# A change to a kernel

A Trainium2 kernel in raw Bass. Each change is traced through the code before it is run; then its result is given, and at the end why.

## The inputs

From the reference program:

~~~python
kernel_name = 'mk_xattn_ffn_d4_seqx_r4_92dd27'
~~~

The reference program's inputs, by name, type and shape:

~~~text
x: float32 [2, 1024, 256]
ctx_768: float32 [2, 77, 192]
mask_BxS2_bf1: bool [2, 77]
mask_BxS_bf1: bool [2, 1024]
L0_xattn_Wq: float32 [256, 512]
L0_xattn_Wk: float32 [192, 512]
L0_xattn_Wv: float32 [192, 512]
L0_xattn_Wo: float32 [512, 256]
L0_xattn_bo: float32 [256]
L0_ffn_gate_weight: float32 [32, 256]
L0_ffn_gate_bias: float32 [32]
L0_ffn_w_gate: float32 [32, 256, 128]
L0_ffn_w_up: float32 [32, 256, 128]
L0_ffn_w_down: float32 [32, 128, 256]
L0_ffn_shared_w_gate: float32 [256, 128]
L0_ffn_shared_w_up: float32 [256, 128]
L0_ffn_shared_w_down: float32 [128, 256]
L0_ffn_anchor_w_gate: float32 [16, 256, 64]
L0_ffn_anchor_w_up: float32 [16, 256, 64]
L0_ffn_anchor_w_down: float32 [16, 64, 256]
L1_xattn_Wq: float32 [256, 256]
L1_xattn_Wk: float32 [192, 256]
L1_xattn_Wv: float32 [192, 256]
L1_xattn_Wo: float32 [256, 256]
L1_ffn_w_q: float32 [256, 2048]
L1_ffn_bn_gamma: float32 [2048]
L1_ffn_bn_beta: float32 [2048]
L1_ffn_keys: float32 [8, 64, 2, 128]
L1_ffn_down_embed: float32 [4096, 256]
L1_ffn_up_embed: float32 [4096, 256]
L2_xattn_Wq: float32 [256, 128]
L2_xattn_Wk: float32 [192, 128]
L2_xattn_Wv: float32 [192, 256]
L2_xattn_W_film_in: float32 [256, 512]
L2_xattn_b_film_in: float32 [512]
L2_xattn_W_film_out: float32 [256, 512]
L2_xattn_b_film_out: float32 [512]
L2_xattn_g_norm_in: float32 [256]
L2_xattn_b_norm_in: float32 [256]
L2_xattn_g_norm_out: float32 [256]
L2_xattn_b_norm_out: float32 [256]
L2_xattn_g_ffn: float32 [256]
L2_xattn_b_ffn: float32 [256]
L2_xattn_W1: float32 [256, 1024]
L2_xattn_b1: float32 [1024]
L2_xattn_W2: float32 [1024, 256]
L2_xattn_b2: float32 [256]
L2_xattn_log_dt: float32 [256]
L2_xattn_A_re: float32 [256, 64]
L2_xattn_A_im: float32 [256, 64]
L2_xattn_C_re: float32 [256, 64]
L2_xattn_C_im: float32 [256, 64]
L2_xattn_D_skip: float32 [256]
L2_xattn_mod_gate: float32 []
L2_ffn_W1: float32 [1024, 256]
L2_ffn_b1: float32 [1024]
L2_ffn_W2: float32 [256, 1024]
L2_ffn_b2: float32 [256]
L3_xattn_Wq: float32 [256, 256]
L3_xattn_bq: float32 [256]
L3_xattn_Wk: float32 [192, 256]
L3_xattn_bk: float32 [256]
L3_xattn_Wv: float32 [192, 256]
L3_xattn_bv: float32 [256]
L3_ffn_ln_gamma: float32 [256]
L3_ffn_ln_beta: float32 [256]
L3_ffn_fc1_q: int32 [256, 1024]
L3_ffn_fc1_scales: float32 [2, 1024]
L3_ffn_fc1_bias: float32 [1024]
L3_ffn_fc2_q: int32 [1024, 256]
L3_ffn_fc2_scales: float32 [8, 256]
L3_ffn_fc2_bias: float32 [256]
~~~

## The kernel

This version passes the check below. Parts that the changes do not touch are left out, as marked.

~~~python
import numpy as np
import math
from contextlib import ExitStack
import concourse.bass as bass
from concourse import mybir
ALU = mybir.AluOpType
ACT = mybir.ActivationFunctionType
AX = mybir.AxisListType
F32 = mybir.dt.float32
BF16 = mybir.dt.bfloat16
I32 = mybir.dt.int32
U32 = mybir.dt.uint32
U8 = mybir.dt.uint8
F16 = mybir.dt.float16
T = 2048
NT = 16
B = 2
D = 256
S2 = 77
# ... lines 20 to 22 left out
SIZE = 53208
# ... lines 24 to 31 left out
        self.e, self.own, self.n, self.last = e, own, {}, None
# ... lines 33 to 36 left out
        self.last = (h, base + self.n[h.name, base])
    def prev(self):
        if self.last:
            self.e.wait_ge(*self.last)
class Arena:
    def __init__(self, mem, at=0):
        self.mem, self.at, self.peak = mem, at, at
    def get(self, *shape, dt=F32, parts=128):
        n = 1
        for s in shape:
            n *= s
        w = n if dt in (F32, I32, U32) else (n + 1) // 2 if dt in (BF16, F16) else (n + 3) // 4
        w = (w + 7) // 8 * 8
        a = self.mem[0:parts, self.at:self.at + w]
        self.at += w
        self.peak = max(self.peak, self.at)
        assert self.at <= SIZE, (self.at, SIZE)
        if dt != F32:
            a = a.bitcast(dt)
        a = a[:, 0:n]
        if len(shape) > 1:
            names = "abcdef"[:len(shape)]
            a = a.rearrange(f"p ({' '.join(names)}) -> p {' '.join(names)}",
                            **{c: s for c, s in zip(names, shape)})
        return a
class Kit:
    def __init__(self, nc, ctx, d, out):
        self.nc, self.ctx, self.d, self.out = nc, ctx, d, out
        self.mem = ctx.enter_context(nc.sbuf_tensor("mem", [128, SIZE], F32))
        self.PS = ctx.enter_context(nc.psum_tensor("PS", [128, 8, 512], F32))
# ... lines 67 to 71 left out
        ar = self.ar = Arena(self.mem)
        self.X = ar.get(NT, D)
        self.HT = ar.get(2, T)
        self.ident = ar.get(128)
        self.ones = ar.get(128)
        self.ctxT = ar.get(2, 2 * S2, parts=96)
        self.st6 = ar.get(NT, 6)
        self.mv = ar.get(NT, 2)
        self.rstd = ar.get(NT)
        self.m8 = ar.get(B * S2, dt=U8, parts=1)
        self.base = ar.at
    def kept(self, **totals):
        return {name: self.new(n) for name, n in totals.items()}
    def sigs(self, **totals):
        self.idle += self.used
        self.used = []
        got = self.kept(**totals)
        self.used = [sig.h for sig in got.values()]
        return got
# ... lines 91 to 110 left out
def bc(ap, axis, shape):
    return ap.unsqueeze(axis).to_broadcast(list(shape))
def mm(e, out, lhsT, rhs, start, stop):
    return e.matmul(out, lhsT, rhs, start=start, stop=stop, skip_group_check=True)
def every(row):
    return row.partition_broadcast(128).rearrange("p a n -> p (a n)")
def rows(a, p=128):
    return a.rearrange("(c p) n -> p c n", p=p)
# ... lines 119 to 122 left out
def either(sa, sv, i):
    return (sv if i % 2 else sa)(i // 2 + 1)
# ... lines 125 to 133 left out
    v(e.tensor_scalar(k.rstd[:, sl], k.mv[:, sl, 1], 1e-5, None, ALU.add), s["var"])
# ... lines 135 to 141 left out
def ln_tile(k, e, dst, src, t, n=D):
    return e.tensor_scalar(dst[:, 0:n], src[:, t, 0:n], k.mv[:, t, 0:1], k.rstd[:, t:t + 1], ALU.subtract, ALU.mult)
# ... lines 144 to 157 left out
TURN_SIGS = dict(tr=16, ht_a=8, ht_v=8)
LN_SIGS = dict(hn=16, **TURN_SIGS)
# ... lines 160 to 166 left out
        v(ln_tile(k, e, Hb[:, t % 4, :], src, t, n), s["hn"])
# ... lines 168 to 194 left out
        v(e.tensor_tensor(hb, hb, bc(vec[:, 1, :], 1, (128, 4, D)), ALU.add), s["af"])
# ... lines 196 to 211 left out
def wait_ht(e, s, *tiles):
    for t in tiles:
        e.wait_ge(*either(s["ht_a"], s["ht_v"], t))
def start(k, ew):
    d = k.d
    s = k.g0 = k.kept(x_in=16 * 7, ones=1)
    def sp(e):
# ... lines 219 to 228 left out
    return dict(sp=sp, dve=dve)
def chunks(H):
    W = H * S2
    return [(c, min(128, W - 128 * c)) for c in range((W + 127) // 128)]
def mask_row_dve(k, e, v, mrow, done):
    e.wait_ge(*k.g0["x_in"](16 * 7))
    v.prev()
    v(e.tensor_copy(mrow[:, :, 0:S2], k.m8.rearrange("p (b k) -> p b k", b=B)))
    v.prev()
    v(e.tensor_scalar(mrow[:, :, 0:S2], mrow[:, :, 0:S2], -1.0, -NEG, ALU.add, ALU.mult))
    for h in range(1, 4):
        v.prev()
        v(e.tensor_copy(mrow[:, :, h * S2:(h + 1) * S2], mrow[:, :, 0:S2]), done if h == 3 else None)
class Attention:
    def __init__(self, k, H, M, scale, Z):
        self.k, self.H, self.M, self.scale, self.Z = k, H, M, scale, Z
        ar = k.ar
        W = H * S2
        self.groups = [(g, min(4, H - 4 * g)) for g in range((H + 3) // 4)]
        self.CH = chunks(H)
        self.parts = [self.CH[q:q + 4] for q in range(0, len(self.CH), 4)]
# ... lines 250 to 264 left out
    def pe(self, e, ln, ready):
        k, s, PS, HT = self.k, self.s, self.k.PS, self.k.HT
# ... lines 267 to 309 left out
        s, PS, X = self.s, self.k.PS, self.k.X
# ... lines 311 to 344 left out
        s, PS = self.s, self.k.PS
# ... lines 346 to 364 left out
class HeadWeights:
    def __init__(self, k, L, H, hd, masked, bo):
        self.k, self.L, self.H, self.hd, self.masked, self.bo = k, L, H, hd, masked, bo
        ar = k.ar
        self.G, self.NG = 128 // hd, H * hd // 128
        G, NG = self.G, self.NG
        self.CH = chunks(H)
        self.WK = ar.get(2, H * hd, parts=96)
        self.WV = ar.get(2, H * hd, parts=96)
        self.WQ = ar.get(NG, D)
        self.WO = ar.get(NG, D)
        self.bor = ar.get(D, parts=1) if bo else None
        self.hm = ar.get(G)
        self.KB = ar.get(NG, 2, G, S2)
# ... lines 379 to 381 left out
        self.M = ar.get(2, 2, H * S2)
        self.Z = ar.get(len(self.CH), 2, D)
        self.mrow = ar.get(B, 4 * S2, parts=1) if masked else None
        self.unit = ar.get(128, parts=1)
# ... lines 386 to 397 left out
    def block(self, i):
        g, kc, b, h = self.blocks[i]
# ... lines 400 to 407 left out
    def pe(self, e):
        k, s, PS = self.k, self.s, self.k.PS
        NG, NB = self.NG, self.NB
        e.wait_ge(*k.g0["x_in"](16 * 7))
        e.wait_ge(*s["xa_w"](self.NW))
        for i in range(2 * NG):
            g, W = i % NG, (self.WK, self.WV)[i // NG]
# ... lines 415 to 420 left out
        for i in range(NB):
            g, kc, b, h = self.blocks[i]
# ... lines 423 to 444 left out
    def act(self, e, a, z):
        k, s, NB = self.k, self.s, self.NB
        for i in range(a, z):
            e.wait_ge(*s["made"](i + 1))
            if i < NB:
                o, kb = self.block(i)
# ... lines 451 to 488 left out
def xattn_heads(k, L, H, hd, scale, masked, bo, ew=None):
    k.ar.at = k.base
# ... lines 491 to 496 left out
    def sp(e):
# ... lines 498 to 520 left out
            v(ln_tile(k, e, Hb[:, t % 4, :], k.X, t, n), s["hn"])
# ... lines 522 to 527 left out
    return dict(sp=sp, pe=pe, act=act, dve=dve)
NE = 32
NA = 16
TOPK = 6
# ... lines 532 to 541 left out
class ExpertWeights:
    LATE = 12
    def __init__(self, k):
        self.k = k
        self.table = k.nc.dram_tensor("scr_rows", (NTILE * 128, WIDE), F32, kind="Internal").ap()
        self.parts = k.nc.dram_tensor("scr_parts", (T * (TOPK + 1), D), F32, kind="Internal").ap()
        end = Arena(k.mem, SIZE - NE * EXP_W - NA * ANC_W - 768 - WIDE)
        self.at = end.at
# ... lines 550 to 586 left out
        at = ar.at
# ... lines 588 to 590 left out
        ar.at = at
        self.P = ar.get(2, 2, 2 * JC, 32)
        self.T = ar.get(2, 2, 2 * JC, 16)
        self.s = k.more(s4_in=160, s4_angle=1, s4_trig=1, s4_chunk=self.NCH, s4_prod=self.NCH, s4_copied=self.NCH)
        self.s.update(k.kept(s4_out=32 * self.NCH // 4))
# ... lines 596 to 605 left out
        def ts(o, i, s0, s1=None, op0=ALU.mult, op1=None, sig=None):
# ... lines 607 to 739 left out
def moe(k, ew):
    d, ar, X, PS, HT = k.d, k.ar, k.X, k.PS, k.HT
    ar.at = k.base
    xe = ar.get(NT, WIDE)
    CM = ar.get(WIDE)
    tri, dest, iota, icol = CM[:, 0:128], CM[:, 128:240], CM[:, 240:272], CM[:, 272:273]
# ... lines 746 to 770 left out
    ar.at = r1
    Kt = ar.get(32, 2, 4 * JC, parts=32)
    ar.at = r1
# ... lines 774 to 776 left out
    H = ar.get(2, 128)
    hT = ar.get(2, 128)
    ar.at = max(ar.at, r1 + 3072)
# ... lines 780 to 804 left out
    s.update(k.fresh(sent=16 * TOPK * NT, sent_a=16 * NT, **{f"y_out{i}": 16 * len(range(i, NTILE, NY)) for i in range(NY)}))
# ... lines 806 to 813 left out
    def sp(e):
# ... lines 815 to 837 left out
        parts = ew.parts.rearrange("(p t k) n -> p t (k n)", t=NT, k=TOPK + 1)
# ... lines 839 to 892 left out
        at = {}
# ... lines 894 to 992 left out
            v(ln_tile(k, e, xe[:, t, 0:D], X, t), s["hn"])
# ... lines 994 to 1167 left out
    def pool(e, p):
        for g in range(5):
            if g < 4:
                e.wait_ge(*s["sh_g"](g + 1))
                e.wait_ge(*s["sh_u"](g + 1))
                if g >= 2:
                    e.wait_ge(*s["sh_y"](2 * (g - 1)))
                p(e.tensor_tensor(AC[:, g % 2, :], UU, SG, ALU.mult), s["sh_ac"])
            if g:
                for q in range(2):
                    n = 2 * (g - 1) + q
                    e.wait_ge(*s["sh_yc"](n + 1))
                    p(e.tensor_tensor(X[:, 2 * n:2 * n + 2, :], X[:, 2 * n:2 * n + 2, :],
                                      YS[:, n % 2, :].rearrange("p (a n) -> p a n", a=2), ALU.add), s["sh_x"])
        e.wait_ge(*ew.s["cleared"](160))
        e.wait_ge(*s["pos"](1))
        for t in range(NT):
            for i in range(TOPK):
                e.indirect_dma_start(ew.table, bass.IndirectOffsetOnAxis(ap=POS[:, i, t:t + 1], axis=0), xe[:, t, :],
                                     None).then_inc(s["sent"].h, 16)
        e.wait_ge(*s["pos_a"](1))
        for n in range(NTILE):
            if n % 4 == 0 and n // 4 < NT:
                t = n // 4
                e.indirect_dma_start(ew.table, bass.IndirectOffsetOnAxis(ap=POSA[:, t:t + 1], axis=0), xe[:, t, :],
                                     None).then_inc(s["sent_a"].h, 16)
            e.wait_ge(*s["meta"](batch_of[n] + 1))
            e.wait_ge(*s["t_yc"](n + 1))
            e.indirect_dma_start(ew.parts, bass.IndirectOffsetOnAxis(ap=IDX[:, n:n + 1], axis=0), Y[:, n % NY, :], None,
                                 bounds_check=T * (TOPK + 1) - 1, oob_is_err=False).then_inc(s[f"y_out{n % NY}"].h, 16)
    return dict(sp=sp, pe=pe, act=act, dve=dve, pool=pool)
# ... lines 1199 to 1206 stand in the diff
    Wq = ar.get(2, 2048)
    WqT = ar.get(16, D)
    KY = ar.get(16, 64)
# ... lines 1210 to 1212 left out
    DT_ = end.get(2, 4096)
    UP = end.get(32, D)
    iota = end.get(128)
    srow = ar.get(2, D, parts=1)
    mcol = ar.get(2)
    C = ar.get(2, D)
    Gm = ar.get(2, 2048)
# ... lines 1220 to 1228 stand in the diff
        e.dma_start(WqT, rows(d["peer_wqT"])).then_inc(w, 16)
# ... lines 1230 to 1237 stand in the diff
        for t in range(NT):
# ... lines 1239 to 1256 stand in the diff
                e.wait_ge(*s["gm"](i - 3))
            for c in range(2):
                last = mm(e, PS[:, i % 4, :], C[:, c, kc * 128:(kc + 1) * 128], Wq[:, c, q * 512:(q + 1) * 512], c == 0, c == 1)
            last.then_inc(s["gm_p"].h, 1)
        wait_ht(e, s, 12, 13)
        e.wait_ge(*s["gm"](8))
        for q in range(16):
            for c in range(2):
                mm(e, PS[:, 4, q:q + 1], Gm[:, c, q * 128:(q + 1) * 128], k.ones[:, 0:1], q == 0 and c == 0, c == 1)
        for q in range(16):
            for c in range(2):
# ... lines 1268 to 1281 stand in the diff
        e.activation(C, PS[:, 0:2, 0:256], ACT.Copy).then_inc(s["cov_c"].h, 1)
        e.wait_ge(*s["var"](5))
        e.activation(av, av, ACT.Sqrt).then_inc(s["std"].h, 1)
# ... lines 1285 to 1304 stand in the diff
            e.wait_ge(*s["gm_p"](i + 1))
            v(e.tensor_tensor(Gm[:, kc, sl], PS[:, i % 4, :], Wq[:, kc, sl], ALU.mult), s["gm"])
        e.wait_ge(*s["colsum"](1))
        v(e.tensor_scalar(av, PS[:, 4, 0:16], 1.0 / T, 1e-5, ALU.mult, ALU.add), s["var"])
        e.wait_ge(*s["std"](5))
        v(e.reciprocal(av, av))
        v.prev()
        v(e.tensor_tensor(av, av, gam, ALU.mult))
        v.prev()
# ... lines 1314 to 1322 stand in the diff
    GG = ar.get(2, 32, 256)
# ... lines 1324 to 1331 left out
    top = ar.get(8, 8)
# ... lines 1333 to 1344 left out
        return 2 * t + q if t < 2 else 6 + 6 * ((t - 2) // 2) + 2 * (t % 2) + q
# ... lines 1346 to 1360 stand in the diff
            for m in range(3):
                last = e.transpose(PS[:, 0, m * 128:(m + 1) * 128], TRS[:, m, :, :].rearrange("p a b -> p (a b)"), k.ident)
            last.then_inc(s["b0"].h, 1)
        def hidden(g, c2):
            bk = 2 + c2 % 2
# ... lines 1366 to 1409 left out
    def act(e):
# ... lines 1411 to 1421 left out
        def turn(t):
# ... lines 1423 to 1425 left out
            e.activation(IDX[:, t % 4, :, :], PS[:, 0, 0:384].rearrange("p (m n) -> p m n", m=3),
                         ACT.Copy).then_inc(s["b0_copied"].h, 1)
# ... lines 1428 to 1441 left out
        for g in range(7):
# ... lines 1443 to 1448 left out
            exp(2 * g + 3)
# ... lines 1450 to 1456 stand in the diff
            e.wait_ge(*s["b0_copied"](sims_at(t, 1) + 1))
# ... lines 1458 to 1526 left out
        for g in range(8):
# ... lines 1528 to 1538 left out
            xs = X[:, 2 * g:2 * g + 2, :]
            v(e.scalar_tensor_tensor(xs, PS[:, 1, :].rearrange("p (a n) -> p a n", a=2), 1.0 / WS, xs, ALU.mult, ALU.add),
              s["pk_x"])
    def pool(e, p):
        for n in range(NS):
            t, q = divmod(n, 8)
            w = IDX[:, t % 4, 2, q * 16:q * 16 + 16]
# ... lines 1546 to 1553 stand in the diff
            wait_ht(e, ln, t)
        for f in range(8):
            n = 8 * g4 + f
            if n >= 4:
                e.wait_ge(*s["ff_act"](n - 3))
            for c in range(2):
                last = mm(e, PS[:, f % 4, :], W1[:, c, f * 128:(f + 1) * 128], HT[:, c, g4 * 512:(g4 + 1) * 512], c == 0, c == 1)
            last.then_inc(s["ff_up"].h, 1)
    def down(g4):
        u = g4 % 2
        e.wait_ge(*s["ff_act"](8 * (g4 + 1)))
        for q in range(2):
            if g4 >= 2:
                e.wait_ge(*s["ff_add"](2 * (g4 - 2) + q + 1))
            else:
                wait_ht(e, ln, 12 + 2 * u + q)
            for j in range(2):
# ... lines 1571 to 1578 stand in the diff
            up(i)
        if i == 1:
            between()
        if i:
            down(i - 1)
def ffn_act(k, e, s, AT_, b1c, func, after):
    for i in range(5):
        if i < 4:
            if i >= 2:
                e.wait_ge(*s["ff_down"](2 * (i - 1)))
            for f in range(8):
                e.wait_ge(*s["ff_up"](8 * i + f + 1))
                e.activation(AT_[:, i % 2, f, :], k.PS[:, f % 4, :], func, bias=b1c[:, f:f + 1]).then_inc(s["ff_act"].h, 1)
        if i:
            after(i - 1)
def ffn_dve(k, e, s, add):
# ... lines 1595 to 1601 stand in the diff
        top = Arena(k.mem, SIZE - 18400)
        self.q1, self.q2 = top.get(2, 1024), top.get(8, D)
# ... lines 1604 to 1610 stand in the diff
        self.b2b = top.get(D)
        self.idb = top.get(128, dt=BF16)
        self.red, self.ws, self.wi = (top.get(2) for _ in range(3))
        self.WK = top.get(2, D, parts=96)
        self.WV = top.get(2, D, parts=96)
        self.WQ = top.get(2, D)
# ... lines 1617 to 1620 left out
    def load_l2f(self, e):
        d, h = self.k.d, self.s["l2f_w"].h
        e.dma_start(self.Wf[0], rows(d["L2f_W1T"])).then_inc(h, 16)
        e.dma_start(self.Wf[1], rows(d["L2f_W2T"])).then_inc(h, 16)
        e.dma_start(self.b1b, every(d["L2f_b1"])).then_inc(h, 16)
        e.dma_start(self.b2b, every(d["L2f_b2"])).then_inc(h, 16)
    def load_l3x(self, e):
        d, h = self.k.d, self.s["l3x_w"].h
        e.dma_start(self.WK, rows(d["L3_Wk"], 96)).then_inc(h, 16)
        e.dma_start(self.WV, rows(d["L3_Wv"], 96)).then_inc(h, 16)
        e.dma_start(self.WQ, rows(d["L3_WqT"])).then_inc(h, 16)
# ... lines 1632 to 1634 left out
    def load_l3f(self, e):
        d, h = self.k.d, self.s["l3f_w"].h
        e.dma_start(self.q1.bitcast(I32), rows(d["fc1_q"])).then_inc(h, 16)
        e.dma_start(self.q2.bitcast(I32), rows(d["fc2_q"])).then_inc(h, 16)
        for c in range(2):
            e.dma_start(self.sc1[:, c, :], every(d["fc1_scales"][c:c + 1, :])).then_inc(h, 16)
# ... lines 1641 to 1647 stand in the diff
        free()
        e.wait_ge(*self.s["tern_sum"](1))
        mm(e, self.k.PS[:, 0, 0:2], self.k.ones, self.red, True, True).then_inc(self.s["tern_p"].h, 1)
        e.wait_ge(*self.s["tern_w"](1))
# ... lines 1652 to 1678 left out
def l2x(k, tw):
    d, ar, X, PS, HT, ctxT = k.d, k.ar, k.X, k.PS, k.HT, k.ctxT
# ... lines 1681 to 1688 stand in the diff
    dsk = ar.get(D)
    mg = ar.get(1)
    s0 = ar.at
    K128 = ar.get(8, D)
    FF = ar.get(2, 8, 2, 128)
    FI = ar.get(8, 2, 2, 128)
# ... lines 1695 to 1706 stand in the diff
    SS = ar.get(2, W)
    SR = ar.get(2, W)
    EE = ar.get(2, W)
    mx = ar.get(2, 4, 8)
# ... lines 1711 to 1731 stand in the diff
            e.dma_start(o_, every(d["L2_" + n_])).then_inc(w, 16)
        e.dma_start(FB[:, 0:512], d["L2_b_film_in"]).then_inc(w, 16)
# ... lines 1734 to 1740 stand in the diff
        e.wait_ge(*k.kernel_out(128))
        for h in range(2):
# ... lines 1743 to 1777 stand in the diff
            wait_ht(e, s, t)
# ... lines 1779 to 1786 stand in the diff
                scores(t + 1)
            e.wait_ge(*s["sel_mean"](t + 1))
            if t >= 2:
# ... lines 1790 to 1811 stand in the diff
                e.wait_ge(*s["sel_read"](t - 1))
            e.activation(SS[:, t % 2, :], PS[:, t % 2, 0:W], ACT.Copy).then_inc(s["sel_copied"].h, 1)
        copy(0)
        for t in range(NT):
            u = t % 2
            if t + 1 < NT:
                copy(t + 1)
# ... lines 1819 to 1848 stand in the diff
            u = t % 2
# ... lines 1850 to 1876 left out
        for q in range(4):
            bk = 4 * (q % 2)
            xs = X1[:, 4 * q:4 * q + 4, :]
# ... lines 1880 to 1887 left out
            v(e.tensor_tensor(xs, xs, PS[:, bk:bk + 4, 0:256], ALU.mult))
# ... lines 1889 to 1894 stand in the diff
            e.wait_ge(*s["sel_sum"](t + 1))
            p(e.tensor_tensor(E4, E4, bc(sm[:, u, :], 2, (128, 4, S2)), ALU.mult))
            p.prev()
            p(e.tensor_tensor(E4[:, 0:2], E4[:, 0:2], E4[:, 2:4], ALU.add))
            p.prev()
            if t >= 2:
# ... lines 1901 to 1909 stand in the diff
    FK = ar.get(2, 4, 256)
# ... lines 1911 to 1925 left out
    def pe(e):
        e.wait_ge(*wk["l2_k"](64))
# ... lines 1928 to 1940 left out
        for lt in range(8):
# ... lines 1942 to 1944 left out
            for jb in range(2):
                for r in range(2):
                    last = mm(e, PS[:, u, :], FI[:, lt, jb, r, :], Q[:, jb, lt // 2, r, :], jb == 0 and r == 0, jb == 1 and r == 1)
            last.then_inc(s["inv"].h, 1)
            if lt >= 2:
# ... lines 1950 to 1957 stand in the diff
            u = i % 2
# ... lines 1959 to 1961 left out
            e.activation(TC, ri(PS[:, 4 * u + 2:4 * u + 4, :]), ACT.Copy).then_inc(s["spec_hi"].h, 1)
# ... lines 1963 to 2017 left out
    def pool(e, p):
        def gg(o, a_, b_, op, sig=None):
            p.prev()
            p(e.tensor_tensor(o, a_, b_, op), sig)
        for i in range(3):
            jb, b = divmod(i, 2)
            e.wait_ge(*s["prod"](i + 1))
            last = combine(gg, MM[b], Q[:, jb, :, :, b * 256:(b + 1) * 256])
            gg(*last, s["freq"])
        e.wait_ge(*s["freq_last"](1))
        for lt in range(8):
            if lt >= 2:
                e.wait_ge(*s["x_out"](lt - 1))
            p(e.tensor_tensor(tmpb[:, lt % 2], two(X1, lt), bc(dsk, 1, (128, 2, D)), ALU.mult), s["skip"])
    return dict(pe=pe, act=act, dve=dve, pool=pool)
def l2_ffn(k, tw, s0, XT0):
    d, ar, X = k.d, k.ar, k.X
    ar.at = s0
    vec = ar.get(4, D)
# ... lines 2037 to 2043 stand in the diff
    def sp(e):
        w = s["l2n_w"].h
        for i, n_ in enumerate(("g_ffn", "b_ffn", "g_norm_out", "b_norm_out")):
            e.dma_start(vec[:, i, :], every(d["L2_" + n_])).then_inc(w, 16)
# ... lines 2048 to 2054 stand in the diff
        affine_pe(k, e, s, Hb)
# ... lines 2056 to 2062 stand in the diff
            ln_sqrt(k, e, s, 5 + 2 * q, QT4[q])
        affine_act(k, e, s, lambda q: ln_sqrt(k, e, s, q, QT4[q]))
        ffn_act(k, e, s, AT_, b1c, ACT.Gelu, sqrts)
    def dve(e, v):
        affine_dve(k, e, v, s, Hb, XT0, vec, lambda q: ln_stats(k, e, v, s, q, XT0, QT4[q]), s["l2n_w"](128))
        def add(t, ps):
            q = t // 4
            v.prev()
            v(e.tensor_tensor(XT0[:, t:t + 2, :], XT0[:, t:t + 2, :], ps, ALU.add), s["ff_add"])
# ... lines 2072 to 2075 left out
            if q < 2:
                e.wait_ge(*s["tr"](12 + 4 * q))
# ... lines 2078 to 2083 left out
            v.prev()
            v(e.tensor_tensor(X[:, 4 * q:4 * q + 4, :], X[:, 4 * q:4 * q + 4, :], hb, ALU.add))
# ... lines 2086 to 2092 stand in the diff
    Wq, ws = tw.Wq, tw.ws
    Hq = ar.get(2, 4, D)
# ... lines 2095 to 2100 left out
    mx1, inv1, sc1, mx2, inv2, sc2 = (ar.get(NT) for _ in range(6))
# ... lines 2102 to 2125 left out
    def sp(e):
# ... lines 2127 to 2240 left out
    def pool(e, p):
        for t in range(NT):
            e.wait_ge(*s["b_out"](t + 1))
            p(e.tensor_tensor(X[:, t, :], X[:, t, :], Yb[:, t % 2, :], ALU.add), s["b_x"])
    return dict(sp=sp, pe=pe, act=act, dve=dve, pool=pool)
def l3x(k, tw):
    ar, X, PS, ctxT = k.ar, k.X, k.PS, k.ctxT
    ar.at = k.base
    KT = ar.get(2, 2 * S2)
    M = ar.get(2, 2, S2)
# ... lines 2251 to 2265 left out
        for kc in range(2):
# ... lines 2267 to 2291 left out
        v(e.tensor_copy(tw.WQ[:, :, D - 1], tw.bqc), s["wq"])
# ... lines 2293 to 2297 left out
        v(e.tensor_copy(*m_evac(1)), s["ev_v"])
# ... lines 2299 to 2301 left out
    return dict(pe=pe, act=act, dve=dve)
def l3f(k, tw):
    ar, X, out = k.ar, k.X, k.out
    ar.at = k.base
    R = ar.get(NT, D)
    Hb = ar.get(2, 4, D)
    AT_ = ar.get(2, 8, 512)
    s = k.sigs(var=8, std=8, af=4, res=8, y_out=128, **TURN_SIGS, **FFN_SIGS)
    def sp(e):
# ... lines 2311 to 2314 left out
                        X[:, t:t + 2, :]).then_inc(s["y_out"].h, 16)
# ... lines 2316 to 2322 stand in the diff
            ln_sqrt(k, e, s, 2 * q + 1, QT4[q])
        affine_act(k, e, s, pre)
        ffn_act(k, e, s, AT_, tw.b1c, ACT.Silu, lambda q: None)
    def dve(e, v):
# ... lines 2327 to 2332 left out
        def add(t, ps):
            v.prev()
            v(e.scalar_tensor_tensor(R[:, t:t + 2, :], ps, 0.5, R[:, t:t + 2, :], ALU.mult, ALU.add), s["ff_add"])
# ... lines 2336 to 2342 stand in the diff
        ew = ExpertWeights(k)
# ... lines 2344 to 2347 left out
        tw = TopWeights(k)
# ... lines 2349 to 2354 left out
        def _(e):
            first["sp"](e)
            for i, st in enumerate(stages):
                if i:
                    k.barrier(e, "sp")
# ... lines 2360 to 2442 left out
    X = "L2_xattn_"
# ... lines 2444 to 2456 left out
    X = "L3_xattn_"
# ... lines 2458 to 2463 left out
    X = "L3_ffn_"
# ... lines 2465 to 2487 left out
~~~

## The check

Each version is built for the chip and then run in the instruction-level simulator with its race detector on. The run must end, and the outputs must be finite and agree with the reference within bounds. A version can fail by a data race, a semaphore race, a deadlock, NaN or inf, wrong values, a read of memory that it has not written, or a refusal by the build. The simulator fills memory that was never written with NaN and refuses most reads of bytes that still belong to an earlier tile.

## Change 1, to the kernel above

~~~diff
--- before.py
+++ after.py
@@ -1199,8 +1199,6 @@
 def peer(k):
     d, ar, X, PS, HT = k.d, k.ar, k.X, k.PS, k.HT
     ar.at = k.base
-    RW = ar.get(16, 64, parts=1)
-    RW2 = RW.rearrange("p (a s) n -> p a (s n)", a=2)
     Mk = ar.get(2, 1024)
     s1 = ar.at
     Hn = ar.get(NT, D)
@@ -1220,9 +1218,13 @@
     av = ar.get(16)
     bv = ar.get(16)
     KA = ar.get(16, 64)
-    s = k.sigs(pk_w=80, var=5, std=5, gram=1, srow=1, cov=1, cov_c=1, gm_p=8, gm=8, colsum=1, ka=1, mk=2, rw=1,
-               **LN_SIGS)
-    wd = k.kept(pk_d=48)
+    wlast = ar.get(2048)
+    dlast = ar.get(4096)
+    BV = wlast.rearrange("p (q n) -> p q n", q=16)
+    assert ar.at <= SIZE - 2 * 8192 - 128
+    s = k.sigs(pk_w=96, var=5, std=5, gram=1, mcol=1, sum_p=1, srow=1, cov=1, cov_c=1, gm_p=8, gm=8, colsum=1, ka=1, mk=2,
+               wq=1, wqt=1, bv_0=1, **LN_SIGS)
+    wd = k.kept(pk_d=64, pk_dt=1)
     def sp(e):
         w = s["pk_w"].h
         e.dma_start(Wq, rows(d["peer_wq"])).then_inc(w, 16)
@@ -1230,8 +1232,10 @@
         e.dma_start(KY, d["peer_keysT"]).then_inc(w, 16)
         e.dma_start(gam, d["bn_gamma"]).then_inc(w, 16)
         e.dma_start(bet, d["bn_beta"]).then_inc(w, 16)
+        e.dma_start(wlast, every(d["peer_wq"][D - 1:D, :])).then_inc(w, 16)
         w = wd["pk_d"].h
         e.dma_start(DT_, rows(d["downT"])).then_inc(w, 16)
+        e.dma_start(dlast, every(d["downT"][D - 1:D, :])).then_inc(w, 16)
         e.dma_start(UP, rows(d["up_embed"])).then_inc(w, 16)
         e.dma_start(iota, every(d["c_iota"])).then_inc(w, 16)
     def pe(e):
@@ -1239,18 +1243,18 @@
             e.wait_ge(*s["hn"](t + 1))
             turn_tile(k, e, s, Hn[:, t, :], t)
             for kc in range(2):
-                mm(e, PS[:, kc, 0:256], Hn[:, t, kc * 128:(kc + 1) * 128], Hn[:, t, :], t == 0, False)
-            mm(e, PS[0:1, 2, 0:256], k.ones[:, 0:1], Hn[:, t, :], t == 0, t == NT - 1)
-            for kc in range(2):
-                last = mm(e, PS[:, 3, 8 * kc:8 * kc + 1], Hn[:, t, kc * 128:(kc + 1) * 128], k.ones[:, 0:1],
-                          t == 0 and kc == 0, t == NT - 1)
+                last = mm(e, PS[:, kc, 0:256], Hn[:, t, kc * 128:(kc + 1) * 128], Hn[:, t, :], t == 0, False)
         last.then_inc(s["gram"].h, 1)
+        e.wait_ge(*s["mcol"](1))
+        for kc in range(2):
+            last = mm(e, PS[0:1, 2, kc * 128:(kc + 1) * 128], mcol[:, kc:kc + 1], k.ident, True, True)
+        last.then_inc(s["sum_p"].h, 1)
         e.wait_ge(*s["srow"](1))
         for kc in range(2):
             last = mm(e, PS[:, kc, 0:256], srow[:, 1, kc * 128:(kc + 1) * 128], srow[:, 0, :], False, True)
         last.then_inc(s["cov"].h, 1)
         e.wait_ge(*s["cov_c"](1))
-        e.wait_ge(*s["pk_w"](80))
+        e.wait_ge(*s["wq"](1))
         for i in range(8):
             kc, q = divmod(i, 4)
             if i >= 4:
@@ -1268,14 +1272,14 @@
                 last = mm(e, PS[:, 5, q:q + 1], Wq[:, c, q * 128:(q + 1) * 128], mcol[:, c:c + 1], q == 0 and c == 0, c == 1)
         last.then_inc(s["colsum"].h, 1)
         e.wait_ge(*s["ka"](1))
+        e.wait_ge(*s["wqt"](1))
         for kc in range(2):
             for q in range(16):
-                last = mm(e, PS[:, 2 * kc + q // 8, (q % 8) * 64:(q % 8) * 64 + 64], WqT[:, q, kc * 128:(kc + 1) * 128],
-                          KA[:, q, :], True, True)
+                o = PS[:, 2 * kc + q // 8, (q % 8) * 64:(q % 8) * 64 + 64]
+                last = mm(e, o, WqT[:, q, kc * 128:(kc + 1) * 128], KA[:, q, :], True, kc == 0)
+                if kc:
+                    last = mm(e, o, BV[:, q, :], KY[:, q, :], False, True)
             last.then_inc(s["mk"].h, 1)
-        for q in range(16):
-            last = mm(e, PS[0:1, 4 + q // 8, (q % 8) * 64:(q % 8) * 64 + 64], bv[:, q:q + 1], KY[:, q, :], True, True)
-        last.then_inc(s["rw"].h, 1)
     def act(e):
         lnT_act(k, e, s)
         e.wait_ge(*s["cov"](1))
@@ -1285,20 +1289,20 @@
         for kc in range(2):
             e.wait_ge(*s["mk"](kc + 1))
             e.activation(Mk[:, kc, :].rearrange("p (a n) -> p a n", a=2), PS[:, 2 * kc:2 * kc + 2, :], ACT.Copy)
-        e.wait_ge(*s["rw"](1))
-        e.activation(RW2, PS[0:1, 4:6, :], ACT.Copy)
     def dve(e, v):
+        v(e.memset(Hn[:, :, D - 1:D], 1.0))
         ln_stats(k, e, v, s, 0, X, QT4[0])
         for t in range(NT):
             if t % 4 == 2 and t < 12:
                 ln_stats(k, e, v, s, t // 4 + 1, X, QT4[t // 4 + 1])
-            v(ln_tile(k, e, Hn[:, t, :], X, t), s["hn"])
+            v(ln_tile(k, e, Hn[:, t, :], X, t, D - 1), s["hn"])
             if t % 2:
                 ht_dve(k, e, v, s, t)
         e.wait_ge(*s["gram"](1))
-        v(e.tensor_copy(srow[:, 0, :], PS[0:1, 2, 0:256]))
-        v(e.tensor_scalar(srow[:, 1, :], PS[0:1, 2, 0:256], -1.0 / T, None, ALU.mult))
-        v(e.tensor_scalar(mcol, PS[:, 3, 0:16].rearrange("p (c n) -> p c n", c=2)[:, :, 0], 1.0 / T, None, ALU.mult), s["srow"])
+        v(e.tensor_scalar(mcol, PS[:, 0:2, 255], 1.0 / T, None, ALU.mult), s["mcol"])
+        e.wait_ge(*s["sum_p"](1))
+        v(e.tensor_scalar(srow[:, 0, :], PS[0:1, 2, 0:256], float(T), None, ALU.mult))
+        v(e.tensor_scalar(srow[:, 1, :], PS[0:1, 2, 0:256], -1.0, None, ALU.mult), s["srow"])
         for i in range(8):
             kc, q = divmod(i, 4)
             sl = slice(q * 512, (q + 1) * 512)
@@ -1314,9 +1318,22 @@
         v(e.tensor_tensor(bv, PS[:, 5, 0:16], av, ALU.mult))
         v.prev()
         v(e.tensor_tensor(bv, bet, bv, ALU.subtract))
-        v(e.tensor_tensor(KA, KY, bc(av, 2, (128, 16, 64)), ALU.mult), s["ka"])
-    return [dict(sp=sp, pe=pe, act=act, dve=dve), peer_main(k, wd, s1, Mk, RW2, DT_, UP, iota)]
-def peer_main(k, wd, s1, Mk, RW2, DT_, UP, iota):
+        v(e.tensor_tensor(KA, KY, bc(av, 2, (128, 16, 64)), ALU.mult))
+        e.wait_ge(*s["bv_0"](1))
+        v.prev()
+        v(e.tensor_copy(BV[:, :, 127], bv), s["ka"])
+    def pool(e, p):
+        e.wait_ge(*s["pk_w"](96))
+        p(e.tensor_tensor(Wq, Wq, bc(wlast, 1, (128, 2, 2048)), ALU.subtract), s["wq"])
+        p(e.tensor_tensor(WqT[:, :, 0:D - 1], WqT[:, :, 0:D - 1], WqT[:, :, D - 1:D].to_broadcast([128, 16, D - 1]), ALU.subtract))
+        p.prev()
+        p(e.memset(WqT[:, :, D - 1:D], 0.0), s["wqt"])
+        p.prev()
+        p(e.memset(BV, 0.0), s["bv_0"])
+        e.wait_ge(*wd["pk_d"](64))
+        p(e.tensor_tensor(DT_, DT_, bc(dlast, 1, (128, 2, 4096)), ALU.subtract), wd["pk_dt"])
+    return [dict(sp=sp, pe=pe, act=act, dve=dve, pool=pool), peer_main(k, wd, s1, Mk, DT_, UP, iota)]
+def peer_main(k, wd, s1, Mk, DT_, UP, iota):
     ar, X, PS, HT = k.ar, k.X, k.PS, k.HT
     ar.at = s1
     SXY = ar.get(2, 16, 64)
@@ -1346,15 +1363,16 @@
     def turn_at(t):
         return 4 + t if t < 2 else 6 + 6 * ((t - 2) // 2) + 4 + t % 2
     def pe(e):
-        e.wait_ge(*wd["pk_d"](48))
+        e.wait_ge(*wd["pk_d"](64))
+        e.wait_ge(*wd["pk_dt"](1))
         def sims(t):
             for q in range(2):
                 i = sims_at(t, q)
                 if i:
                     e.wait_ge(*s["b0_copied"](i))
                 for c in range(2):
-                    mm(e, PS[:, 0, :], HT[:, c, t * 128:(t + 1) * 128], Mk[:, c, q * 512:(q + 1) * 512], c == 0, False)
-                mm(e, PS[:, 0, :], k.ones[0:1, :], RW2[:, q, :], False, True).then_inc(s["b0"].h, 1)
+                    last = mm(e, PS[:, 0, :], HT[:, c, t * 128:(t + 1) * 128], Mk[:, c, q * 512:(q + 1) * 512], c == 0, c == 1)
+                last.then_inc(s["b0"].h, 1)
         def turn(t):
             e.wait_ge(*s["b0_copied"](turn_at(t)))
             e.wait_ge(*s["trs"](t + 1))
@@ -1450,7 +1468,7 @@
             turn(2 * g + 3)
         ln_sqrt(k, e, s, 0, range(14))
     def dve(e, v):
-        e.wait_ge(*wd["pk_d"](48))
+        e.wait_ge(*wd["pk_d"](64))
         v(e.tensor_copy(IR, bc(iota, 2, (128, 128, 16))))
         def prep(t):
             u = t % 2
@@ -1546,8 +1564,8 @@
             e.wait_ge(*s["rowhot"](n + 1))
             p(e.tensor_tensor(R[:, n % 2, :, :], R[:, n % 2, :, :], bc(w, 1, (128, 32, 16)), ALU.mult), s["weighted"])
     return dict(pe=pe, act=act, dve=dve, pool=pool)
-FFN_SIGS = dict(ff_up=32, ff_act=32, ff_down=8, ff_add=8)
-def ffn_pe(k, e, s, ln, AT_, W1, W2, b2r, between):
+FFN_SIGS = dict(ff_up=32, ff_act=32, ff_down=8, ff_add=8, b2=4)
+def ffn_pe(k, e, s, ln, AT_, W1, W2, between):
     PS, HT = k.PS, k.HT
     def up(g4):
         for t in QT4[g4]:
@@ -1571,8 +1589,7 @@
                 tl = 2 * q + j
                 o = PS[:, 4 + 2 * u + q, j * 256:(j + 1) * 256]
                 for f in range(8):
-                    mm(e, o, AT_[:, u, f, tl * 128:(tl + 1) * 128], W2[:, f, :], f == 0, False)
-                last = mm(e, o, k.ones[0:1, :], b2r, False, True)
+                    last = mm(e, o, AT_[:, u, f, tl * 128:(tl + 1) * 128], W2[:, f, :], f == 0, f == 7)
             last.then_inc(s["ff_down"].h, 1)
     for i in range(5):
         if i < 4:
@@ -1595,7 +1612,13 @@
     for g4 in range(4):
         for q in range(2):
             e.wait_ge(*s["ff_down"](2 * g4 + q + 1))
+            e.wait_ge(*s["b2"](g4 + 1))
             add(4 * g4 + 2 * q, k.PS[:, 4 + 2 * (g4 % 2) + q, :].rearrange("p (a n) -> p a n", a=2))
+def bias_pool(e, p, s, rows_, bias):
+    for q in range(4):
+        e.wait_ge(*s["af"](q + 1))
+        xs = rows_[:, 4 * q:4 * q + 4, :]
+        p(e.tensor_tensor(xs, xs, bc(bias, 1, (128, 4, D)), ALU.add), s["b2"])
 class TopWeights:
     def __init__(self, k):
         self.k = k
@@ -1604,7 +1627,7 @@
         self.sc1, self.sc2 = top.get(2, 1024), top.get(8, D)
         self.b1c = top.get(8)
         self.vec = top.get(2, D)
-        self.b2r = top.get(D, parts=1)
+        self.b2f = top.get(D)
         self.Wf = [top.get(2, 1024), top.get(8, D)]
         self.Wq = [top.get(2, 1024, dt=BF16), top.get(8, D, dt=BF16)]
         self.b1b = top.get(1024)
@@ -1641,7 +1664,7 @@
         for c in range(8):
             e.dma_start(self.sc2[:, c, :], every(d["fc2_scales"][c:c + 1, :])).then_inc(h, 16)
         e.dma_start(self.b1c, d["fc1_bias"]).then_inc(h, 16)
-        e.dma_start(self.b2r, d["fc2_bias"]).then_inc(h, 16)
+        e.dma_start(self.b2f, every(d["fc2_bias"])).then_inc(h, 16)
         e.dma_start(self.vec[:, 0, :], every(d["ln_gamma"])).then_inc(h, 16)
         e.dma_start(self.vec[:, 1, :], every(d["ln_beta"])).then_inc(h, 16)
     def ternary_pe(self, e, free):
@@ -1681,8 +1704,8 @@
     ar.at = k.base
     XT0 = ar.get(NT, D)
     X1 = ar.get(NT, D)
-    AT = ar.get(T, parts=S2)
-    ZF = ar.get(2, 1024, parts=S2)
+    AT = ar.get(T, parts=S2 + 1)
+    ZF = ar.get(2, 1024, parts=S2 + 1)
     FB = ar.get(1024, parts=1)
     gin = ar.get(D)
     bin_ = ar.get(D)
@@ -1695,12 +1718,14 @@
     s1 = ar.at
     WK = ar.get(2, 128, parts=96)
     WV = ar.get(2, 256, parts=96)
-    WQ = ar.get(4, D, parts=32)
+    WQ = ar.get(D)
     WF = ar.get(2, 1024)
     tm8 = ar.get(NT, dt=U8)
     tmf = ar.get(NT)
-    KT = ar.get(4, 2 * S2, parts=32)
+    KB = ar.get(2, 4, S2)
     VT = ar.get(2, 2 * S2)
+    hm = ar.get(4)
+    unit = ar.get(128, parts=1)
     M = ar.get(2, 2, 4 * S2)
     W = 4 * S2
     mrow = ar.get(B, W, parts=1)
@@ -1711,21 +1736,13 @@
     t8 = ar.get(4, 8)
     sm = ar.get(2, 4)
     AM = ar.get(2, S2)
-    s = k.sigs(l2_w=192, var=2, std=2, made=14, ev_a=7, ev_v=7, zf_p=4, zf=4, film_b=1, mask_row=1, sel_s=NT,
+    s = k.sigs(l2_w=192, var=2, std=2, kv=3, kb=1, v_copied=2, made=4, made_copied=4, zf_p=4, zf=4, film_b=1, mask_row=1, wq=1,
+               at_1=1, zf_b=32, sel_s=NT,
                sel_copied=NT, sel_read=NT, sel_e=NT, sel_exp=NT, sel_sum=NT, sel_mean=NT, sel_turned=NT, sel_at=NT, film_p=4,
                film=4, **LN_SIGS)
     wk = k.kept(l2_k=64)
     def h3(a_):
         return a_.rearrange("p (h j) -> p h j", h=4)
-    def ev(i):
-        return either(s["ev_a"], s["ev_v"], i)
-    def evac(i):
-        if i < 4:
-            return KT[:, i, :], PS[0:32, i, 0:2 * S2]
-        if i < 6:
-            return VT[:, i - 4, :], PS[:, i - 4, 0:2 * S2]
-        h, kc = divmod(i - 6, 2)
-        return M[:, kc, :, h * S2:(h + 1) * S2], PS[:, (i - 6) % 4, 0:2 * S2].rearrange("p (b j) -> p b j", b=2)
     def sp(e):
         w = s["l2_w"].h
         for o_, n_ in ((gin, "g_norm_in"), (bin_, "b_norm_in"), (dsk, "D_skip"), (mg, "mod_gate")):
@@ -1734,7 +1751,7 @@
         e.dma_start(FB[:, 512:1024], d["L2_b_film_out"]).then_inc(w, 16)
         e.dma_start(WK, rows(d["L2_Wk"], 96)).then_inc(w, 16)
         e.dma_start(WV, rows(d["L2_Wv"], 96)).then_inc(w, 16)
-        e.dma_start(WQ, rows(d["L2_WqT"], 32)).then_inc(w, 16)
+        e.dma_start(WQ, d["L2_WqT"]).then_inc(w, 16)
         e.dma_start(WF[:, :, 0:512], rows(d["L2_W_film_in"])).then_inc(w, 16)
         e.dma_start(WF[:, :, 512:1024], rows(d["L2_W_film_out"])).then_inc(w, 16)
         e.dma_start(tm8, d["mask1T"]).then_inc(w, 16)
@@ -1743,35 +1760,35 @@
             e.dma_start(tile4(K128, h), tok4(k.kern)[h]).then_inc(wk["l2_k"].h, 16)
         e.dma_start(FF.rearrange("p j l r n -> p (j l r n)"), d["c_fwd"]).then_inc(wk["l2_k"].h, 16)
         e.dma_start(FI.rearrange("p l j r n -> p (l j r n)"), d["c_inv"]).then_inc(wk["l2_k"].h, 16)
+        e.wait_ge(*s["film_b"](1))
+        for b in range(2):
+            e.dma_start(ZF[S2:S2 + 1, b, :], FB).then_inc(s["zf_b"].h, 16)
     def pe(e):
         for t in range(NT):
             e.wait_ge(*s["hn"](t + 1))
             turn_tile(k, e, s, XT0[:, t, :], t)
         e.wait_ge(*s["l2_w"](192))
-        for i in range(6):
-            o, w = (PS[0:32, i, 0:2 * S2], WK[:, :, i * 32:(i + 1) * 32]) if i < 4 else \
-                   (PS[:, i - 4, 0:2 * S2], WV[:, :, (i - 4) * 128:(i - 3) * 128])
-            if i >= 4:
-                e.wait_ge(*ev(i - 4))
+        for i in range(3):
+            w = WV[:, :, (i - 1) * 128:i * 128] if i else WK
+            o = PS[:, i, 0:2 * S2]
             mm(e, o, w[:, 0, :], ctxT[:, 0, :], True, False)
-            mm(e, o, w[:, 1, :], ctxT[:, 1, :], False, True).then_inc(s["made"].h, 1)
-        for h in range(4):
-            e.wait_ge(*ev(h))
-            for kc in range(2):
-                i = 6 + 2 * h + kc
-                e.wait_ge(*ev(i - 2 if i < 8 else i - 4))
-                mm(e, PS[:, (i - 6) % 4, 0:2 * S2], WQ[:, h, kc * 128:(kc + 1) * 128], KT[:, h, :], True,
-                   True).then_inc(s["made"].h, 1)
-        e.wait_ge(*ev(4))
-        e.wait_ge(*ev(5))
+            mm(e, o, w[:, 1, :], ctxT[:, 1, :], False, True).then_inc(s["kv"].h, 1)
+        e.wait_ge(*s["v_copied"](2))
         for i in range(4):
             b, q = divmod(i, 2)
-            e.wait_ge(*ev(10 + i))
             for c in range(2):
-                last = mm(e, PS[0:S2, i, :], VT[:, c, b * S2:(b + 1) * S2], WF[:, c, q * 512:(q + 1) * 512], c == 0, c == 1)
+                last = mm(e, PS[0:S2, 4 + i, :], VT[:, c, b * S2:(b + 1) * S2], WF[:, c, q * 512:(q + 1) * 512], c == 0, c == 1)
             last.then_inc(s["zf_p"].h, 1)
-        e.wait_ge(*s["zf"](4))
+        e.wait_ge(*s["kb"](1))
+        e.wait_ge(*s["wq"](1))
         e.wait_ge(*s["mask_row"](1))
+        for i in range(4):
+            kc, b = divmod(i, 2)
+            last = mm(e, PS[:, i, 0:W], WQ[:, kc * 128:(kc + 1) * 128], KB[:, b].rearrange("p h j -> p (h j)"), True, kc == 0)
+            if kc:
+                last = mm(e, PS[:, i, 0:W], unit, mrow[:, b, 0:W], False, True)
+            last.then_inc(s["made"].h, 1)
+        e.wait_ge(*s["made_copied"](4))
         def scores(t):
             b, u = t // 8, t % 2
             o = PS[:, u, 0:W]
@@ -1779,8 +1796,8 @@
             if t >= 2:
                 e.wait_ge(*s["sel_copied"](t - 1))
             for c in range(2):
-                mm(e, o, HT[:, c, t * 128:(t + 1) * 128], M[:, c, b, :], c == 0, False)
-            mm(e, o, k.ones[0:1, :], mrow[:, b, 0:W], False, True).then_inc(s["sel_s"].h, 1)
+                last = mm(e, o, HT[:, c, t * 128:(t + 1) * 128], M[:, c, b, :], c == 0, c == 1)
+            last.then_inc(s["sel_s"].h, 1)
         scores(0)
         for t in range(NT):
             if t + 1 < NT:
@@ -1790,22 +1807,26 @@
                 e.wait_ge(*s["sel_at"](t - 1))
             e.transpose(PS[0:S2, 2 + t % 2, 0:128], AM[:, t % 2, :], k.ident).then_inc(s["sel_turned"].h, 1)
         e.wait_ge(*s["sel_at"](NT))
-        e.wait_ge(*s["film_b"](1))
+        e.wait_ge(*s["zf"](4))
+        e.wait_ge(*s["zf_b"](32))
         for q in range(4):
             if q >= 2:
                 e.wait_ge(*s["film"](q - 1))
             for t in QT4[q]:
                 bk = 4 * (q % 2) + t % 4
-                mm(e, PS[:, bk, :], AT[:, t * 128:(t + 1) * 128], ZF[:, q // 2, 0:512], True, False)
-                last = mm(e, PS[:, bk, :], k.ones[0:1, :], FB[:, 0:512], False, True)
+                last = mm(e, PS[:, bk, :], AT[:, t * 128:(t + 1) * 128], ZF[:, q // 2, 0:512], True, True)
             last.then_inc(s["film_p"].h, 1)
     def act(e):
         ln_sqrt(k, e, s, 0, range(14, 16))
         for t in range(0, NT, 2):
             ht_act(k, e, s, t)
-        for i in range(0, 14, 2):
+        for i in range(2):
+            e.wait_ge(*s["kv"](i + 2))
+            e.activation(VT[:, i, :], PS[:, i + 1, 0:2 * S2], ACT.Copy).then_inc(s["v_copied"].h, 1)
+        for i in range(4):
             e.wait_ge(*s["made"](i + 1))
-            e.activation(*evac(i), ACT.Copy).then_inc(s["ev_a"].h, 1)
+            e.activation(M[:, i // 2, i % 2, :], PS[:, i, 0:W], ACT.Copy).then_inc(s["made_copied"].h, 1)
+        e.wait_ge(*s["at_1"](1))
         def copy(t):
             e.wait_ge(*s["sel_s"](t + 1))
             if t >= 2:
@@ -1819,30 +1840,43 @@
             e.wait_ge(*s["sel_e"](t + 1))
             e.activation(EE[:, u, :], EE[:, u, :], ACT.Exp, scale=32.0 ** -0.5).then_inc(s["sel_exp"].h, 1)
             e.wait_ge(*s["sel_turned"](t + 1))
-            e.activation(AT[:, t * 128:(t + 1) * 128], PS[0:S2, 2 + u, 0:128], ACT.Copy).then_inc(s["sel_at"].h, 1)
+            e.activation(AT[0:S2, t * 128:(t + 1) * 128], PS[0:S2, 2 + u, 0:128], ACT.Copy).then_inc(s["sel_at"].h, 1)
         ln_sqrt(k, e, s, 1, range(NT))
     def dve(e, v):
+        v(e.memset(XT0[:, :, D - 1:D], 1.0))
         ln_stats(k, e, v, s, 0, X, range(14, 16))
         for t in range(NT):
-            v(ln_tile(k, e, XT0[:, t, :], X, t), s["hn"])
+            v(ln_tile(k, e, XT0[:, t, :], X, t, D - 1), s["hn"])
             if t % 2:
                 ht_dve(k, e, v, s, t)
+        v(e.tensor_reduce(hm, k.ident.rearrange("p (g n) -> p g n", g=4), AX.X, ALU.add))
+        v(e.memset(unit, 0.0))
+        v.prev()
+        v(e.memset(unit[:, 127:128], 1.0))
+        mask_row_dve(k, e, v, mrow, s["mask_row"])
         e.wait_ge(*s["l2_w"](192))
-        v(e.tensor_copy(tmf, tm8))
-        v.prev()
-        v(e.tensor_scalar(tmf, tmf, 0.25, None, ALU.mult))
-        for i in range(1, 14, 2):
-            e.wait_ge(*s["made"](i + 1))
-            v(e.tensor_copy(*evac(i)), s["ev_v"])
+        v(e.tensor_tensor(WQ[:, 0:D - 1], WQ[:, 0:D - 1], WQ[:, D - 1:D].to_broadcast([128, D - 1]), ALU.subtract))
+        v.prev()
+        v(e.memset(WQ[:, D - 1:D], 0.0), s["wq"])
+        e.wait_ge(*s["kv"](1))
+        v(e.tensor_tensor(KB, PS[:, 0, 0:2 * S2].rearrange("p (b j) -> p b j", b=2).unsqueeze(2).to_broadcast([128, 2, 4, S2]),
+                          hm.unsqueeze(1).unsqueeze(3).to_broadcast([128, 2, 4, S2]), ALU.mult), s["kb"])
+        v(e.tensor_scalar(FB, FB, mg[0:1, 0:1], None, ALU.mult))
+        v.prev()
+        for o_ in (0, 512):
+            v(e.tensor_scalar(FB[:, o_:o_ + 256], FB[:, o_:o_ + 256], 1.0, None, ALU.add), s["film_b"] if o_ else None)
         for i in range(4):
             e.wait_ge(*s["zf_p"](i + 1))
-            v(e.tensor_scalar(ZF[:, i // 2, i % 2 * 512:i % 2 * 512 + 512], PS[0:S2, i, :], mg[0:S2, 0:1], None, ALU.mult),
+            v(e.tensor_scalar(ZF[0:S2, i // 2, i % 2 * 512:i % 2 * 512 + 512], PS[0:S2, 4 + i, :], mg[0:S2, 0:1], None, ALU.mult),
               s["zf"])
-        v(e.tensor_scalar(FB, FB, mg[0:1, 0:1], None, ALU.mult))
-        v.prev()
-        for o_ in (0, 512):
-            v(e.tensor_scalar(FB[:, o_:o_ + 256], FB[:, o_:o_ + 256], 1.0, None, ALU.add), s["film_b"] if o_ else None)
-        mask_row_dve(k, e, v, mrow, s["mask_row"])
+        v(e.tensor_copy(tmf, tm8))
+        v.prev()
+        v(e.tensor_scalar(tmf, tmf, 0.25, None, ALU.mult))
+        e.wait_ge(*s["tr"](NT))
+        v(e.tensor_tensor(XT0[:, :, D - 1], X[:, :, D - 1], k.mv[:, :, 0], ALU.subtract))
+        v.prev()
+        v(e.tensor_tensor(XT0[:, :, D - 1], XT0[:, :, D - 1], k.rstd, ALU.mult))
+        v.prev()
         def heads():
             return [(h, slice(h * S2, (h + 1) * S2)) for h in range(4)]
         for t in range(NT):
@@ -1889,6 +1923,7 @@
             v.prev()
             v(e.tensor_tensor(xs, xs, PS[:, bk:bk + 4, 256:512], ALU.add), s["film"])
     def pool(e, p):
+        p(e.memset(AT, 1.0), s["at_1"])
         for t in range(NT):
             u = t % 2
             E4 = h3(EE[:, u, :])
@@ -1901,9 +1936,9 @@
                 e.wait_ge(*s["sel_turned"](t - 1))
             p(e.tensor_tensor(AM[:, u, :], E4[:, 0], E4[:, 1], ALU.add), s["sel_mean"])
     return [dict(sp=sp, pe=pe, act=act, dve=dve, pool=pool),
-            convolution(k, wk, s1, XT0, X1, AT, ZF, FB, dsk, K128, FF, FI),
+            convolution(k, wk, s1, XT0, X1, AT, ZF, dsk, K128, FF, FI),
             l2_ffn(k, tw, s0, XT0)]
-def convolution(k, wk, s1, XT0, X1, AT, ZF, FB, dsk, K128, FF, FI):
+def convolution(k, wk, s1, XT0, X1, AT, ZF, dsk, K128, FF, FI):
     ar, PS, HT = k.ar, k.PS, k.HT
     ar.at = s1
     Q = ar.get(2, 4, 2, 512)
@@ -1950,8 +1985,7 @@
                 e.wait_ge(*s["film_read"](lt - 1))
             for b in range(B):
                 t = b * 8 + lt
-                mm(e, PS[:, 4 + 2 * u + b, :], AT[:, t * 128:(t + 1) * 128], ZF[:, b, 512:1024], True, False)
-                last = mm(e, PS[:, 4 + 2 * u + b, :], k.ones[0:1, :], FB[:, 512:1024], False, True)
+                last = mm(e, PS[:, 4 + 2 * u + b, :], AT[:, t * 128:(t + 1) * 128], ZF[:, b, 512:1024], True, True)
             last.then_inc(s["film_out"].h, 1)
     def act(e):
         for i in range(6):
@@ -2037,7 +2071,7 @@
     W1 = ar.get(2, 1024)
     b1c = ar.get(8)
     W2 = ar.get(8, D)
-    b2r = ar.get(D, parts=1)
+    b2b = ar.get(D)
     Hb = ar.get(2, 4, D)
     AT_ = ar.get(2, 8, 512)
     s = k.sigs(l2n_w=128, var=12, std=12, af=4, **TURN_SIGS, **FFN_SIGS)
@@ -2048,7 +2082,7 @@
         e.dma_start(W1, rows(d["L2_W1"])).then_inc(w, 16)
         e.dma_start(W2, rows(d["L2_W2"])).then_inc(w, 16)
         e.dma_start(b1c, d["L2_b1"]).then_inc(w, 16)
-        e.dma_start(b2r, d["L2_b2"]).then_inc(w, 16)
+        e.dma_start(b2b, every(d["L2_b2"])).then_inc(w, 16)
         tw.load_l2f(e)
         tw.load_l3x(e)
     def pe(e):
@@ -2056,7 +2090,7 @@
         e.wait_ge(*s["l2n_w"](128))
         def bank0_free():
             e.wait_ge(*s["ff_act"](13))
-        ffn_pe(k, e, s, s, AT_, W1, W2, b2r, lambda: tw.ternary_pe(e, bank0_free))
+        ffn_pe(k, e, s, s, AT_, W1, W2, lambda: tw.ternary_pe(e, bank0_free))
     def act(e):
         def sqrts(q):
             ln_sqrt(k, e, s, 4 + 2 * q, QT4[q])
@@ -2086,7 +2120,10 @@
             ln_stats(k, e, v, s, 5 + 2 * q, X, QT4[q])
         tw.ternary_dve(e, v)
         ffn_dve(k, e, s, add)
-    return dict(sp=sp, pe=pe, act=act, dve=dve)
+    def pool(e, p):
+        e.wait_ge(*s["l2n_w"](128))
+        bias_pool(e, p, s, XT0, b2b)
+    return dict(sp=sp, pe=pe, act=act, dve=dve, pool=pool)
 def bitffn(k, tw):
     ar, X, PS = k.ar, k.X, k.PS
     ar.at = k.base
@@ -2316,7 +2353,7 @@
         e.wait_ge(*s["y_out"](128))
     def pe(e):
         affine_pe(k, e, s, Hb)
-        ffn_pe(k, e, s, s, AT_, tw.sc1, tw.sc2, tw.b2r, lambda: None)
+        ffn_pe(k, e, s, s, AT_, tw.sc1, tw.sc2, lambda: None)
     def act(e):
         def pre(q):
             ln_sqrt(k, e, s, 2 * q, QT4[q])
@@ -2336,7 +2373,11 @@
             v.prev()
             v(e.tensor_tensor(X[:, t:t + 2, :], X[:, t:t + 2, :], R[:, t:t + 2, :], ALU.add), s["res"])
         ffn_dve(k, e, s, add)
-    return dict(sp=sp, pe=pe, act=act, dve=dve)
+    def pool(e, p):
+        p(e.tensor_scalar(tw.b2f, tw.b2f, 0.5, None, ALU.mult))
+        p.prev()
+        bias_pool(e, p, s, X, tw.b2f)
+    return dict(sp=sp, pe=pe, act=act, dve=dve, pool=pool)
 def program(nc, d, out):
     with ExitStack() as ctx:
         k = Kit(nc, ctx, d, out)
~~~

### Trace

1. Hunks in order.
 - `peer`: RW and RW2 go; `wlast` and `dlast` arrive, with `BV` a view of `wlast`. Signals `mcol`, `sum_p`, `wq`, `wqt`, `bv_0`, `pk_dt` are new. `pk_w` is now 96 and `pk_d` 64.
 - `peer` PE: sums come from Gram column 255 (banks 0, 1), bank 2 holds the transposed mean, and `BV` matmuls are added into banks 2, 3. A pool function is added.
 - `peer_main`: the row matmul is removed and a `pk_dt` wait added.
 - `ffn_*`: the bias matmul goes, replaced by `bias_pool` and signal `b2`. `b2r` becomes `b2f`.
 - `l2x`: AT and ZF have 78 partitions. WQ, KB, `hm`, `unit` are new forms. K and V use banks 0 to 2, `zf_p` banks 4 to 7, `made` banks 0 to 3. XT0 column 255 is 1, then restored.
 - `convolution`, `l2_ffn`, `l3f`: FB is dropped and pool bias functions added.

2. Space in `peer`, in words. X 4096, HT 4096, ident and ones 256, ctxT 312, st6 96, mv 32, rstd 16, m8 40 give base 8944. Mk 2048, Hn 4096, Wq 4096, WqT 4096, KY 1024 reach 24304. The left-out lines 1210 to 1212 must hold `gam`, `bet` and the end arena, so 32 more: 24336. srow 512, mcol 8, C 512, Gm 4096, av and bv 32, KA 1024 reach 30520. With 2048 and 4096 it is 36664, and the assert allows 53208 - 16384 - 128 = 36696. It holds with 32 words (128 bytes) left.

3. Does the algebra of `peer` survive a 1 in column 255? A layer-normed row sums to zero, so x255 is minus the rest, and subtracting the last weight row from all rows gives the same product with row 255 at zero. Gram column 255 is then the column sum; `mcol` is it over T, `srow[0]` is T·m and `srow[1]` is -m, so the rank-one matmul subtracts T·m·m. Feature 255 gets T - T = 0. `BV[:, q, 127]` = bv places the bias in row 127 of the kc=1 output, which meets the 1. Values close.

4. Order in `peer`. Pool waits `pk_w(96)`, subtracts into Wq and signals `wq`; PE waits it. The BV memset overwrites `wlast` after `p.prev()` on a later pool instruction than its reader. DVE waits `bv_0(1)`, writes column 127 and signals `ka`, which PE awaits before the BV matmuls. `gam`, `bet` and KY reach DVE through `colsum`, whose PE chain passes `wq`, itself after all 96. DVE's read of `PS[:, 0:2, 255]` comes after `gram`, and the next PE write to banks 0, 1 waits `srow`. The PSUM page of the Trainium skill allows a synchronised read of a partial sum. The groups in banks 2, 3 each start and finish before the next start, so a cleared bank costs nothing. Closed.

5. FFN bias. Pool adds to rows of quarter q after `af(q+1)`, by when the normalised copy is in Hb; DVE's `add` waits `b2(g4 + 1)`. In `l3f` the scale 0.5 on `b2f` matches the 0.5 on `ps`. `b2f` takes 256 words, as did `b2r`. Where `l3f_w` is awaited is left out; `sc1` and `sc2` are used in that stage with no printed wait either, so the order lies in earlier lines. `b2` of 4 matches.

6. `l2x` AT and ZF. Pool memsets all 78 partitions of AT to 1 and signals `at_1`; ACT waits it and writes only `AT[0:S2]`. Row 77 of ZF comes by DMA from FB after `film_b`, the last FB write; PE waits `zf_b(32)`, both DMAs in full, and `zf(4)`. Every byte of the K=78 operands is written.

7. `l2x` scores. `hm[p, h]` is 1 where p // 32 == h, since ident is summed over groups of 32. KB masks K by head, so WQ^T·KB gives 308 columns at once, within one bank of 512. `unit` adds `mrow` to row 127 for kc=1. M is read after `made_copied(4)`. Banks 0 to 2 are free for `made`: PE waits `kb(1)` for bank 0 and `v_copied(2)` for 1 and 2. Bank 3 was not touched by kv. Closed.

8. XT0 column 255 is restored after `tr(NT)`, when all 16 transposes have read it, from X, mv and rstd of 16 tiles. Closed.

9. `zf_p` moved from banks 0..3 to `PS[0:S2, 4 + i, :]`, banks 4 to 7. Which earlier readers hold those? In `peer` the Gram sits in 0 and 1 beside `turn_tile`, and `wait_ht(e, s, 12, 13)` precedes the writes to banks 4 and 5; in `down`, `wait_ht(e, ln, 12 + 2 * u + q)` precedes bank 4 + 2u + q. So tile t is turned in bank 4 + t % 4, and tiles 12 to 15 end in banks 4 to 7.

10. Are those reads finished before `zf_p`? PE waits `l2_w(192)`, its own kv matmuls, then `v_copied(2)`. ACT issues the V copies after `ht_act` for 12 and 14, and the PSUM page gives ACT's queue as strict FIFO, so banks 4 and 6 close. By `either`, odd tiles belong to DVE through `ht_v`. Tile 13: DVE runs `ht_dve(13)` before the `ln_tile` that gives `hn(16)`, which PE awaited for tile 15, so bank 5 closes. Tile 15: `hn(16)` is signalled before `ht_dve(15)`, and that copy reads bank 7.

11. Is there any later wait on DVE before i=3 writes bank 7? `kb(1)`, `wq(1)` and `mask_row(1)` would follow DVE's copy, but all stand after the `zf_p` loop. ACT's V copies wait only `kv`, which PE alone raises. The old loop had `e.wait_ge(*ev(10 + i))`, including DVE's `ev_v`, and used banks 0 to 3; both are gone. No printed line orders DVE's read of bank 7 before PE's write to `PS[0:77, 7, :]`. The Trainium skill, on PSUM, says two engines on one bank and quadrant collide. Time probably separates the two in practice, but no semaphore does.

12. The forecast: space, algebra and other handovers hold. The one open place is bank 7, DVE's copy of turned tile 15 against the fourth `zf_p` matmul, unordered on every schedule as far as the lines show. A race detector should report it; the residual doubt is the hidden body of `ht_dve` and `turn_tile`.

Verdict before the run: it fails with a data race (chance of passing: 21 in 100).

### Result

The version failed with a data race.

~~~text
PsumBankConflict: PSUM bank conflict (core 0): PE WRITE(PS) and the earlier DVE READ(PS) both use PSUM bank 7, partitions 0-31, and nothing orders them: the earlier instruction is DVE instruction #3363 and engine PE is only synchronized with DVE instructions through #3362.
Prior Instruction I-23760 : DVE TensorCopy wait:S[signal59]>=65 out=[dt.float32@mem_set+6016:[[53208, 128], [2048, 2], [1, 128]]] in=[dt.float32@PS_set+3584:[[4096, 128], [1, 256]]]  update:S[signal61]++1
Current Instruction I-16394 :  PE Matmult out=[dt.float32@PS_set+3584:[[4096, 77], [1, 512]]] in=[dt.float32@mem_set+34808:[[53208, 128], [1, 512]], dt.float32@mem_set+37061:[[53208, 128], [1, 77]]] start_tensor_calc=True stop_tensor_calc=False tile_size=(128, 128) tile_position=(0, 0) 
~~~

## Trying a fix

Steps 9 to 11 found this fault. DVE #3363 (I-23760) reads 256 columns of bank 7 into `HT`, the copy of turned tile 15. PE I-16394 is a 77-partition `zf_p` matmul writing that bank, synchronized only through DVE #3362. PE needs `ht_v` for tile 15.

~~~diff
--- before.py
+++ after.py
@@ -1775,4 +1775,5 @@
             mm(e, o, w[:, 1, :], ctxT[:, 1, :], False, True).then_inc(s["kv"].h, 1)
         e.wait_ge(*s["v_copied"](2))
+        wait_ht(e, s, 15)
         for i in range(4):
             b, q = divmod(i, 2)
~~~

`wait_ht(e, s, 15)` asks `ht_v(8)`, its declared total, so DVE's last copy ends before any `zf_p` write. DVE order covers tile 13, and `v_copied(2)` covers 12 and 14. No deadlock arises: that copy needs only PE's transposes, issued earlier. No count or space changes. Remaining banks 0 to 3 and film handovers have waits. The residual risk is a second fault in a later stage or in numbers, hidden behind this one. Chance of passing: 82 in 100.

The patched version passed the check.

The run confirms that one wait for tile 15 clears the race, and no second fault stood behind it; the patched version was not run on a chip. The patch cures the fault with a real order and adds a single wait. It gives up only the overlap of DVE's last copy with all four `zf_p` products, though the fourth alone writes bank 7. That tiles 12 to 14 were ordered rests partly on left-out bodies. The same wait could instead stand in the loop just before the product with `i == 3`, the only one that writes bank 7; that placement was not run.

## Why change 1 failed

The deciding rule comes from the message and the Trainium skill's page on PSUM: two engines on one bank and quadrant need an order. Before the change these products used banks 0 to 3, behind `e.wait_ge(*ev(10 + i))`; the change moved the banks and dropped that wait. On a chip an overlap raises `PSUM_COLLISION`, and an early matmul would destroy tile 15. Whether timing permits either is not run.

The trace in hindsight. Step 11 decided it, and step 10 holds in clearing banks 4, 5 and 6: a wait for tile 15 alone was enough.

Step 9 inferred bank 4 + t % 4 from waits, because `turn_tile` and `ht_dve` are left out; the message confirms bank 7 for tile 15. Step 2's 32 words for `gam` and `bet` and step 5's `l3f_w` order rest on left-out lines. The patched version, which differs only in the added wait, supports the closures of steps 3 to 8 in the simulator.

To carry over. When a change moves matmul outputs to other PSUM banks, find the last access, read or write, that each other engine makes to each new bank in the same quadrants, and check that PE's waits order that very access before the matmul and not merely an instruction before it.
